# A change to a kernel

A Trainium2 kernel in Tile. Each change is traced through the code before it is run; then its result is given, and at the end why.

## The inputs

From the reference program:

~~~python
kernel_name = 'mk_decoder_postln_d2_seqx_r4_4b9cbd'
~~~

The reference program's inputs, by name, type and shape:

~~~text
x: float32 [8, 256, 256]
ctx_768: float32 [8, 77, 192]
L0_attn_Wq: float32 [256, 256]
L0_attn_Wk: float32 [256, 256]
L0_attn_Wv: float32 [256, 512]
L0_attn_Wg: float32 [256, 512]
L0_attn_gk_w1: float32 [256, 16]
L0_attn_gk_w2: float32 [16, 256]
L0_attn_gk_b2: float32 [256]
L0_attn_g_norm_w: float32 [128]
L0_attn_Wo: float32 [512, 256]
L0_xattn_Wq: float32 [256, 256]
L0_xattn_bq: float32 [256]
L0_xattn_Wkv: float32 [512, 192]
L0_xattn_bkv: float32 [512]
L0_xattn_Wo: float32 [256, 256]
L0_xattn_bo: float32 [256]
L0_ffn_Wg: float32 [256, 8]
L0_ffn_W1: float32 [8, 256, 512]
L0_ffn_W2: float32 [8, 256, 512]
L0_ffn_W3: float32 [8, 512, 256]
L1_attn_Wq: float32 [256, 256]
L1_attn_bq: float32 [256]
L1_attn_Wk: float32 [256, 256]
L1_attn_bk: float32 [256]
L1_attn_Wv: float32 [256, 256]
L1_attn_bv: float32 [256]
L1_attn_Wo: float32 [256, 256]
L1_attn_bo: float32 [256]
L1_xattn_Wq: float32 [256, 256]
L1_xattn_bq: float32 [256]
L1_xattn_Wk: float32 [192, 256]
L1_xattn_bk: float32 [256]
L1_xattn_Wv: float32 [192, 256]
L1_xattn_bv: float32 [256]
L1_xattn_Wo: float32 [256, 256]
L1_xattn_bo: float32 [256]
L1_ffn_gate_w: float32 [8, 256]
L1_ffn_w1: float32 [8, 256, 256]
L1_ffn_b1: float32 [8, 256]
L1_ffn_w2: float32 [8, 256, 256]
L1_ffn_b2: float32 [8, 256]
~~~

## The kernel

This version passes the check below. Parts that the changes do not touch are left out, as marked.

~~~python
from contextlib import ExitStack
import numpy as np
import concourse.bass as bass
import concourse.tile as tile
from concourse import mybir
from concourse._compat import with_exitstack
from concourse.masks import make_identity
F32 = mybir.dt.float32
BF16 = mybir.dt.bfloat16
I32 = mybir.dt.int32
AF = mybir.ActivationFunctionType
ALU = mybir.AluOpType
AX = mybir.AxisListType
PSUM = bass.MemoryType.PSUM
P = 128
B, S, D = 8, 256, 256
NT = B * S
NC = NT // P
NG = NT // 512
KV, DC = 77, 192
H, DH = 16, 16
GH, DV = 4, 128
NE = 8
FF = 512
CAP = int(1.25 * NT / NE)
NB0 = 2 * NT // P + NE - 1
NBS = 2 * NT // P + NE // 2
NS = -(-CAP // P)
NB1 = NE * NS
EPS = 1e-5
BIG = 1e30
LEAST = 1.8048514e-35
WIDTHS = (1, 2, 4, 8, 16, 32, 64, 128)
ORDERED = {mybir.EngineType.PE, mybir.EngineType.Activation, mybir.EngineType.DVE, mybir.EngineType.Pool}
NEAR = 6
@with_exitstack
def decoder_kernel(ctx: ExitStack, tc: tile.TileContext, a, out):
    nc = tc.nc
    cpool = ctx.enter_context(tc.tile_pool(name="const", bufs=1))
    small = ctx.enter_context(tc.tile_pool(name="small", bufs=4))
    ps = ctx.enter_context(tc.tile_pool(name="ps", bufs=8, space=PSUM))
    dram = ctx.enter_context(tc.tile_pool(name="dram", bufs=1, space=bass.MemoryType.DRAM))
    def mm(dst, pairs):
        n = len(pairs)
        for i, (l, r) in enumerate(pairs):
            nc.tensor.matmul(dst, l, r, start=(i == 0), stop=(i == n - 1))
    def load(pool, name, src, shape, pattern=None, eng=None, **kw):
        t = pool.tile(shape, F32, tag=name, name=name)
        (eng or nc.sync).dma_start(out=t, in_=src.rearrange(pattern, **kw) if pattern else src)
        return t
    def load_k(pool, name, src, n, eng=None):
        return load(pool, name, src, [P, src.shape[0] // P, n], "(c p) n -> p c n", p=P, eng=eng)
    def load_192(pool, name, src, n, eng=None):
        t = pool.tile([P, 2, n], F32, tag=name, name=name)
        (eng or nc.sync).dma_start(out=t[:, 0, :], in_=src[0:P, :])
        (eng or nc.sync).dma_start(out=t[0:DC - P, 1, :], in_=src[P:DC, :])
        return t
    def load_row(pool, name, src):
        n = src.shape[0]
        t = pool.tile([P, n], F32, tag=name, name=name)
        nc.gpsimd.dma_start(out=t, in_=src.partition_broadcast(P))
        return t
    def load_col(pool, name, src, eng=None):
        return load(pool, name, src, [P, src.shape[0] // P], "(c p) -> p c", eng, p=P)
    ident = cpool.tile([P, P], F32, tag="ident", name="ident")
    make_identity(nc, ident)
    mhalf = cpool.tile([P, GH], F32, tag="mhalf", name="mhalf")
    nc.gpsimd.memset(mhalf, -0.5)
    ones = cpool.tile([P, P], F32, tag="ones", name="ones")
    nc.gpsimd.memset(ones, 1.0)
    x = cpool.tile([P, NC, D], F32, tag="x", name="x")
    xT = cpool.tile([P, 2, NT], F32, tag="xT", name="xT")
    def load_batch(b):
        nc.sync.dma_start(
            out=x[:, 2 * b:2 * b + 2, :],
            in_=a["x"][S * b:S * (b + 1), :].rearrange("(c p) d -> p c d", p=P),
        )
    load_batch(0)
    def xt(dc, c):
        return xT[:, dc, c * P:(c + 1) * P]
    aw = ctx.enter_context(tc.tile_pool(name="attn_w", bufs=1, reuse_waits="tile"))
    waiting = {}
    def moments(b, y):
        st = small.tile([P, 2, 6], F32, tag="st2", name="st2")
        mv = small.tile([P, 2, 2], F32, tag="mv2", name="mv2")
        rs = small.tile([P, 2], F32, tag="rs2", name="rs2")
        nm = small.tile([P, 2], F32, tag="nm2", name="nm2")
        for c in range(2):
            nc.vector.bn_stats(st[:, c, :], y[:, c, :])
        for c in range(2):
            nc.vector.bn_aggr(mv[:, c, :], st[:, c, :])
        nc.gpsimd.tensor_scalar(rs, mv[:, :, 1], EPS, None, ALU.add)
        nc.gpsimd.tensor_tensor(rs, rs, mhalf[:, 0:2], ALU.pow)
        nc.gpsimd.tensor_scalar(nm, mv[:, :, 0], -1.0, None, ALU.mult)
        nc.gpsimd.tensor_tensor(nm, nm, rs, ALU.mult)
        waiting[b] = y, rs, nm
    def norm(b):
        y, rs, nm = waiting.pop(b)
        for c in range(2):
            nc.scalar.activation(
                x[:, 2 * b + c, :], y[:, c, :], AF.Identity, bias=nm[:, c:c + 1], scale=rs[:, c:c + 1]
            )
    def add_residual(b, p, res, wk):
        y = wk.tile([P, 2, D], F32, tag="y2", name="y2")
        nc.vector.tensor_tensor(y, p, res, ALU.add)
        moments(b, y)
    def keep_rate(n):
        p = ps.tile([P, 512], F32, tag="ps", name="p_none")
        for i in range(n):
            nc.tensor.matmul(p[:, 0:P], ident, ident, start=True, stop=True)
    def turn_batch(b):
        pt = ps.tile([P, 2, 2, P], F32, tag="ps", name="pt_x")
        for c in range(2):
            for dc in range(2):
                nc.tensor.transpose(pt[:, dc, c, :], x[:, 2 * b + c, dc * P:(dc + 1) * P], ident)
        nc.scalar.copy(
            xT[:, :, S * b:S * (b + 1)], pt.rearrange("p k c t -> p k (c t)")
        )
    def round_of(steps, b):
        return [
            (lambda f=f, n=b + ahead, args=args: f(n, *args))
            for f, ahead, *args in steps if 0 <= b + ahead < B
        ]
    def run(calls):
        with tc.manual_schedule(engines=ORDERED):
            for f in calls:
                f()
    def alternate(first, second):
        n, m = len(first), len(second)
        r = [((k + 1) / n, 0, f) for k, f in enumerate(first)] + [((k + 1) / m, 1, f) for k, f in enumerate(second)]
        return [f for _, _, f in sorted(r, key=lambda e: e[:2])]
    def gla(late_loads):
        back = ExitStack()
        bw = back.enter_context(tc.tile_pool(name="gla_bw", bufs=1, side="right", reuse_waits="tile"))
        bk = back.enter_context(tc.tile_pool(name="gla_bk", bufs=2, side="right", reuse_waits="tile"))
        front = ExitStack()
        wp = front.enter_context(tc.tile_pool(name="gla_w", bufs=1, reuse_waits="tile"))
        gp = front.enter_context(tc.tile_pool(name="gla_g", bufs=2, reuse_waits="tile"))
        wk = front.enter_context(tc.tile_pool(name="gla_wk", bufs=2, reuse_waits="tile"))
        w1 = wp.tile([P, 2, 32], F32, tag="w1", name="w1")
        w2 = wp.tile([64, 256], F32, tag="w2", name="w2")
        one = wp.tile([64, 1], F32, tag="one", name="one")
        nc.vector.memset(w1, 0.0)
        nc.vector.memset(w2, 0.0)
        nc.vector.memset(one, 0.0)
        nc.sync.dma_start(
            out=w1[:, :, 0:16], in_=a["L0_attn_gk_w1"].rearrange("(c p) n -> p c n", p=P)
        )
        wq = load_k(wp, "wq", a["L0_attn_Wq"], 256)
        nc.gpsimd.dma_start(out=one[16:17, :], in_=a["c_iota"][0:1, 1:2])
        for i in range(2):
            nc.gpsimd.dma_start(out=w2[32 * i:32 * i + 16, :], in_=a["L0_attn_gk_w2"])
        nc.gpsimd.dma_start(out=w2[16:17, :], in_=a["L0_attn_gk_b2"].unsqueeze(0))
        wkk = load_k(wp, "wkk", a["L0_attn_Wk"], 256)
        gw = load_col(bw, "gw", a["L0_attn_g_norm_w"])
        load_batch(1)
        wv = load_k(wp, "wv", a["L0_attn_Wv"], 512)
        wg = load_k(wp, "wg", a["L0_attn_Wg"], 512)
        near_mask = load(wp, "near", a["c_near"], [P, NEAR, 32], "p (l t) -> p l t", l=NEAR)
        load_batch(2)
        wo = load_k(bw, "wo", a["L0_attn_Wo"], 256)
# ... lines 162 to 164 left out
        def kept(pool, shape, tag, value, n=2):
            r = []
            for i in range(n):
                t = pool.tile(shape, F32, tag=f"{tag}{i}", name=f"{tag}{i}")
                (nc.gpsimd if len(made) % 2 else nc.vector).memset(t, value)
                made.append(t)
                r.append(t)
            return r
        made = []
        halves = {w: kept(wp, [P, S // w, 4], f"halves{w}", 1.0) for w in WIDTHS[:-1]}
        qls, kls, rts, ez = {}, {}, {}, {}
        aTs = kept(bw, [P, 2, 2, P], "aT", 0.0, 4)
        qT, kT, v, gate, bT, po_, on, near_ = {}, {}, {}, {}, {}, {}, {}, {}
        def turn_in(b):
            pt = ps.tile([P, 2, 2, P], F32, tag="ps", name="pt_in")
            for c in range(2):
                for dc in range(2):
                    nc.tensor.transpose(pt[:, dc, c, :], x[:, 2 * b + c, dc * P:(dc + 1) * P], ident)
            nc.scalar.copy(xT[:, :, S * b:S * (b + 1)], pt.rearrange("p k c t -> p k (c t)"))
        def queries_keys(b):
            for name, w, d in (("q", wq, qT), ("k", wkk, kT)):
                d[b] = gp.tile([P, 2, S], F32, tag=name, name=name + "T")
                p = ps.tile([P, 2, S], F32, tag="ps", name="p_" + name)
                for j in range(2):
                    mm(p[:, j, :], [
                        (w[:, dc, j * P:(j + 1) * P], xT[:, dc, S * b:S * (b + 1)]) for dc in range(2)
                    ])
                nc.scalar.activation(
                    d[b].rearrange("p j t -> p (j t)"), p.rearrange("p j t -> p (j t)"),
                    AF.Copy, scale=0.125 if name == "q" else 1.0,
                )
        def low_rank(b):
            p = ps.tile([P, 2, S], F32, tag="ps", name="p_r")
            for dc in range(2):
                mm(p[32 * dc:32 * dc + 32, 0, :], [(w1[:, dc, :], xT[:, dc, S * b:S * (b + 1)])])
            rts[b] = wk.tile([64, S], F32, tag="rt", name="rt")
            nc.scalar.activation(rts[b], p[0:64, 0, :], AF.Identity, bias=one[:, 0:1])
        def decays(b):
            rt = rts.pop(b)
            z = ps.tile([P, 2, S], F32, tag="ps", name="p_z")
            for j in range(2):
                mm(z[:, j, :], [(w2[:, j * P:(j + 1) * P], rt)])
            e = wk.tile([P, 2, S], F32, tag="e", name="e", bufs=1)
            flat = [t.rearrange("p j t -> p (j t)") for t in (e, z)]
            nc.scalar.activation(flat[0], flat[1], AF.Abs)
            nc.scalar.activation(flat[0], flat[0], AF.Exp, scale=-1.0)
            nc.scalar.activation(flat[0], flat[0], AF.Ln, bias=ones[:, 0:1])
            ez[b] = e, z
        def two(b, l):
            return halves[WIDTHS[l]][b % 2][:, :, 1:3]
        def logarithm(b):
            e, z = ez[b]
            nc.vector.scalar_tensor_tensor(e, z, 0.0, e, ALU.min, ALU.subtract)
        def decay(b):
            e, _ = ez.pop(b)
            nc.scalar.activation(
                two(b, 0), e.rearrange("p j t -> p (j t)").rearrange("p (n h) -> p n h", h=2), AF.Exp, scale=1.0 / 16.0
            )
            qls[0, b], kls[1, b] = qT[b], kT[b]
        def levels(b, first, end):
            for l, w in enumerate(WIDTHS[first:end], first):
# ... lines 226 to 230 left out
                for n, d, side in (("q", qls, 1), ("k", kls, 0)):
# ... lines 232 to 235 left out
                    t = d[w, b] = gp.tile([P, 2, P if last else S], F32, tag=f"{n}l{w}", name=f"{n}l{w}")
# ... lines 237 to 248 left out
        def values(b, c):
            if b == B:
                return [lambda: None] * 3
            if c == 0:
                v[b] = bk.tile([P, 2, 512], F32, tag="v", name="v")
            p = ps.tile([P, 512], F32, tag="ps", name="p_v")
            return [
                lambda dc=dc: nc.tensor.matmul(
                    p, xt(dc, 2 * b + c), wv[:, dc, :], start=(dc == 0), stop=(dc == 1)
                ) for dc in range(2)
            ] + [lambda: nc.scalar.copy(v[b][:, c, :], p)]
        def first_values(b, c):
            if b == 0:
                for f in values(b, c):
                    f()
        def gates(b, c):
            if c == 0:
                gate[b] = bk.tile([P, 2, 512], F32, tag="gate", name="gate")
            p = ps.tile([P, 512], F32, tag="ps", name="p_g")
            mm(p, [(xt(dc, 2 * b + c), wg[:, dc, :]) for dc in range(2)])
            nc.scalar.activation(gate[b][:, c, :], p, AF.Silu)
        def near(b, c):
            p = near_[b, c] = [ps.tile([P, 2, NEAR, 32], F32, tag="ps", name="p_near") for _ in range(2)]
# ... lines 272 to 274 left out
            for l in range(NEAR):
# ... lines 276 to 280 left out
                for j in range(2):
                    for i in range(4):
                        ts = slice(c * P + 32 * i, c * P + 32 * i + 32)
                        for h in range(2):
                            r = slice(64 * h, 64 * h + 64)
                            mm(p[h][32 * i:32 * i + 32, j, l, :], [(k[r, j, ts], q[r, j, ts])])
            copy()
        def near_sums(b, c):
            p = near_.pop((b, c))
            m = wk.tile([P, 2, 2, NEAR, 32], F32, tag="m", name="m")
# ... lines 291 to 294 left out
            s = wk.tile([P, 2, 2, 32], F32, tag="s", name="s")
# ... lines 296 to 298 left out
            for i in range(4):
                r = slice(32 * i, 32 * i + 32)
                (nc.gpsimd.tensor_copy if i % 2 else nc.vector.tensor_copy)(aT[r, :, :, r], s[r])
        def far(b, c):
            p = [ps.tile([P, 2, 2, P], F32, tag="ps", name="p_far") for _ in range(2)]
            o = c * P
            for w, s0, s1, t0, t1 in ((64, 0, 64, 64, 128), (32, 0, 64, 32, 64), (32, 64, 128, 96, 128)):
                for j in range(2):
                    for h in range(2):
                        r = slice(64 * h, 64 * h + 64)
                        mm(p[h][s0:s1, 0, j, t0:t1], [
                            (kls[w, b][r, j, o + s0:o + s1], qls[w, b][r, j, o + t0:o + t1])
                        ])
            if c:
                for j in range(2):
                    for h in range(2):
                        r = slice(64 * h, 64 * h + 64)
                        mm(p[h][:, 1, j, :], [(kls[P, b][r, j, :], qls[P, b][r, j, :])])
            aT = aTs[2 * (b % 2) + c]
            for h in range(2):
# ... lines 319 to 321 left out
            if c:
                bT[b] = bk.tile([P, 2, 2, P], F32, tag="bT", name="bT")
                for h in range(2):
                    nc.scalar.copy(bT[b][:, h], p[h][:, 1])
        def outputs(b, c):
            aT = aTs[2 * (b % 2) + c]
            po = ps.tile([P, GH, DV], F32, tag="ps", name="p_o")
            for h in range(GH):
                hv = slice(h * DV, (h + 1) * DV)
                pairs = [(aT[:, h % 2, h // 2, :], v[b][:, c, hv])]
                if c:
                    pairs.append((bT[b][:, h % 2, h // 2, :], v[b][:, 0, hv]))
                mm(po[:, h, :], pairs)
            sq = bk.tile([P, DV], F32, tag="sq", name="sq")
            ss = small.tile([P, GH], F32, tag="ss", name="ss")
            for h in range(GH):
                nc.scalar.activation(sq, po[:, h, :], AF.Square, accum_out=ss[:, h:h + 1])
            nc.gpsimd.tensor_scalar(ss, ss, 1.0 / DV, EPS, ALU.mult, ALU.add)
            nc.gpsimd.tensor_tensor(ss, ss, mhalf, ALU.pow)
            po_[b, c] = po, ss
        def gated(b, c):
            po, ss = po_.pop((b, c))
            on[b, c] = bk.tile([P, GH, DV], F32, tag="on", name="on")
            for h in range(GH):
                nc.vector.scalar_tensor_tensor(
                    on[b, c][:, h, :], po[:, h, :], ss[:, h:h + 1],
                    gate[b][:, c, h * DV:(h + 1) * DV], ALU.mult, ALU.mult,
                )
        def turn(b, c):
            o = on.pop((b, c))
            pt = ps.tile([P, GH, P], F32, tag="ps", name="pt_o")
            for h in range(GH):
                nc.tensor.transpose(pt[:, h, :], o[:, h, :], ident)
            on[b, c, "T"] = oT = bk.tile([P, GH, P], F32, tag="oT", name="oT")
            nc.scalar.copy(oT.rearrange("p h t -> p (h t)"), pt.rearrange("p h t -> p (h t)"))
        def project(b):
            py = ps.tile([P, 2, D], F32, tag="ps", name="p_y")
            for c in range(2):
                oT = on.pop((b, c, "T"))
                mm(py[:, c, :], [(oT[:, h, :], wo[:, h, :]) for h in range(GH)])
            add_residual(b, py, x[:, 2 * b:2 * b + 2, :], bk)
        def project_now(b):
            if b != B - 2:
                project(b)
# ... lines 366 to 394 left out
        def first():
            p = ps.tile([P, 512], F32, tag="ps", name="p_first")
            for i in range(4):
                nc.tensor.transpose(p[:, i * P:(i + 1) * P], ident, ident)
            t = small.tile([P, 1], F32, tag="first", name="first")
            nc.scalar.copy(t, p[:, 0:1])
        run([first])
        for b in range(-2, B - 1):
            run(round_of(steps, b))
            if b == -1:
                nc.gpsimd.tensor_scalar(wo, wo, gw[:, 0:1], None, ALU.mult)
        last = round_of(steps, B - 1)
        n = 9
# ... lines 408 to 410 left out
    def max_buffers(pool):
        r = []
        for i in range(2):
            m = pool.tile([P, 2, 4, 32], BF16, tag=f"mx{i}", name=f"mx{i}", bufs=1)
            nc.gpsimd.memset(m, 0.0)
            r.append(m)
        return r
    class Steps:
        def __init__(self, w, mxs, wk, bk, clamp=None):
            self.wq, self.bq, _, _, _, _, self.wo, self.bo = w
            self.mxs, self.wk, self.bk, self.clamp = mxs, wk, bk, clamp
            self.qT, self.m, self.mT, self.u, self.o, self.y, self.py = {}, {}, {}, {}, {}, {}, {}
        def less(self, b):
            if b not in self.m:
                self.m[b] = self.wk.tile([P, 2, 4, 4], F32, tag="m", name="m")
            return self.m[b]
        def queries(self, b, t):
            if t == 0:
                self.qT[b] = self.wk.tile([P, 2, S], F32, tag="qT", name="qT", bufs=3)
            p = ps.tile([P, S], F32, tag="ps", name="p_q")
            mm(p, [(self.wq[:, dc, t * P:(t + 1) * P], xT[:, dc, S * b:S * (b + 1)]) for dc in range(2)])
            nc.scalar.activation(self.qT[b][:, t, :], p, AF.Identity, bias=self.bq[:, t:t + 1], scale=0.25)
        def parts(self, b):
            m, mx = self.m.pop(b), self.mxs[b % 2]
            if self.clamp is not None:
                nc.vector.tensor_scalar(m, m, -self.clamp, self.clamp - 80.0, ALU.max, ALU.min)
            nc.vector.tensor_copy(mx[:, :, :, 0:4], m)
            nc.vector.tensor_tensor(m, m, mx[:, :, :, 0:4], ALU.subtract)
            nc.vector.tensor_copy(mx[:, :, :, 4:8], m)
            nc.vector.tensor_tensor(mx[:, :, :, 8:12], m, mx[:, :, :, 4:8], ALU.subtract)
        def less_max(self, b):
            mx = self.mxs[b % 2]
            p = ps.tile([P, 2, P], BF16, tag="ps", name="p_mx")
            for c in range(2):
                nc.tensor.transpose(p[:, c, :], mx[:, c].rearrange("p j d -> p (j d)"), identb)
            self.mT[b] = self.wk.tile([P, S], BF16, tag="mT", name="mT")
            nc.scalar.copy(self.mT[b], p.rearrange("p c q -> p (c q)"))
        def shift(self, b, tiles, t, n):
            for a_ in range(2):
                for j in range(4):
                    r = slice(32 * j, 32 * j + 32)
                    nc.tensor.matmul(
                        tiles[j][0:n, a_, :], chosen[r, 2 * t + a_, 0:n], self.mT[b][r, :],
                        start=False, stop=(a_ == 1), skip_group_check=True,
                    )
        def keep(self, b, h, pv):
            if h == 0:
                self.u[b] = self.bk.tile([P, 4, S], F32, tag="u", name="u")
            nc.scalar.copy(
                self.u[b][:, 2 * h:2 * h + 2, :].rearrange("p t q -> p (t q)"),
                pv.rearrange("p t q -> p (t q)"),
            )
        def divide(self, b):
            u = self.u.pop(b)
            o = self.o[b] = self.bk.tile([P, 2, H, DH], F32, tag="o", name="o")
            for c in range(2):
                pt = ps.tile([P, H, 32], F32, tag="ps", name="pt_u")
# ... lines 468 to 472 left out
                rc = small.tile([P, H], F32, tag="rc", name="rc")
# ... lines 474 to 477 left out
        def residual(self, b):
            if self.bo is None:
                self.y[b] = x[:, 2 * b:2 * b + 2, :]
                return
            xb = self.y[b] = self.bk.tile([P, 2, D], F32, tag="xb", name="xb")
            nc.gpsimd.tensor_tensor(
                xb, x[:, 2 * b:2 * b + 2, :], self.bo.unsqueeze(1).broadcast_to([P, 2, D]), ALU.add
            )
        def turn(self, b):
            o = self.o[b]
            pt = ps.tile([P, 2, 2, P], F32, tag="ps", name="pt_o")
            for c in range(2):
                for dc in range(2):
                    nc.tensor.transpose(
                        pt[:, c, dc, :], o[:, c, 8 * dc:8 * dc + 8, :].rearrange("p h d -> p (h d)"), ident
                    )
            oT = self.o[b] = self.bk.tile([P, 2, 2, P], F32, tag="oT", name="oT")
            nc.scalar.copy(oT.rearrange("p c k t -> p (c k t)"), pt.rearrange("p c k t -> p (c k t)"))
        def project(self, b):
            oT = self.o.pop(b)
            py = self.py[b] = ps.tile([P, 2, D], F32, tag="ps", name="p_y")
            for c in range(2):
                mm(py[:, c, :], [(oT[:, c, dc, :], self.wo[:, dc, :]) for dc in range(2)])
        def settle(self, b):
            add_residual(b, self.py.pop(b), self.y.pop(b), self.bk)
    def xcontext(w, ctxT, es):
        wkk, bk, wv, bv = w[2:6]
        kvp = es.enter_context(tc.tile_pool(name="x_kv", bufs=1, reuse_waits="tile"))
        keys = kvp.tile([P, 2, B, 2, KV], F32, tag="keys", name="keys")
        vals = kvp.tile([P, B, H, 32], F32, tag="vals", name="vals")
        nc.gpsimd.memset(vals[:, :, :, DH:32], 1.0)
        def key_part(t, four):
            p = ps.tile([P, 4, KV], F32, tag="ps", name="p_k")
# ... lines 511 to 522 left out
        def value_part(b):
            p = ps.tile([P, D], F32, tag="ps", name="p_v")
            s = slice(b * KV, (b + 1) * KV)
            mm(p[0:KV, :], [(ctxT[:, 0, s], wv[:, 0, :]), (ctxT[0:64, 1, s], wv[0:64, 1, :])])
            nc.vector.tensor_tensor(
                vals[0:KV, b, :, 0:DH],
                p[0:KV, :].rearrange("p (h d) -> p h d", h=H),
                bv[0:KV, :].rearrange("p (h d) -> p h d", h=H), ALU.add,
            )
        def context(b, part):
            if part == 2:
                value_part(b)
            elif b in (0, 2):
                key_part(part, b // 2)
        return context, keys, vals
    def xattn(w, given, clamp, route, es):
        context, keys, vals = given
        wk = es.enter_context(tc.tile_pool(name="x_wk", bufs=2, reuse_waits="tile"))
        st = Steps(w, max_buffers(wk), wk, wk, clamp)
        def maxima(b, c):
            tiles = [ps.tile([P, 4, KV], F32, tag="ps", name="p_s") for _ in range(4)]
            for t in range(2):
                for j in range(4):
                    r = slice(32 * j, 32 * j + 32)
                    mm(tiles[j][:, 2 * t:2 * t + 2, :].rearrange("p a m -> p (a m)"), [(
                        st.qT[b][r, t, c * P:(c + 1) * P],
                        keys[r, t, b, :, :].rearrange("p a m -> p (a m)"),
                    )])
            for j, p in enumerate(tiles):
                nc.vector.tensor_reduce(st.less(b)[:, c, j, :], p, AX.X, ALU.max, negate=True)
        weights = {}
        def weigh(b, t):
            tiles = [ps.tile([P, 2, S], F32, tag="ps", name="p_st") for _ in range(4)]
# ... lines 556 to 563 left out
            e = weights[b, t] = wk.tile([P, 4, 2, S], F32, tag="e", name="e", bufs=2)
# ... lines 565 to 568 left out
        def clip(b, t):
            e = weights[b, t][0:KV]
            nc.vector.tensor_scalar(e, e, LEAST, 1.0, ALU.max, ALU.min)
        def average(b, h):
            pv = ps.tile([P, 2, S], F32, tag="ps", name="p_pv")
            for i in range(2):
                for j in range(4):
                    mm(
                        pv[32 * j:32 * j + 32, i, :],
                        [(vals[0:KV, b, 8 * h + 4 * i + j, :], weights[b, h][0:KV, j, i, :])],
                    )
            st.keep(b, h, pv)
# ... lines 581 to 617 left out
        (store, _), (logits, _), (rank, _) = route(0, 2)[0], route(1, 2)[1], route(2, 2)[1]
# ... lines 619 to 662 left out
    def self_attn(w, masks, bring, add, bias, es, fs):
        wkk, bk, wv, bv = w[2:6]
        tk = es.enter_context(tc.tile_pool(name="s_tk", bufs=2, side="right", reuse_waits="tile"))
        kvp = fs.enter_context(tc.tile_pool(name="s_kv", bufs=1, side="right", reuse_waits="tile"))
        wk = fs.enter_context(tc.tile_pool(name="s_wk", bufs=2, side="right", reuse_waits="tile"))
        st = Steps(w, max_buffers(kvp), wk, tk)
        vals = []
        for i in range(2):
            v = kvp.tile([P, 2, H, 32], F32, tag=f"vals{i}", name=f"vals{i}")
# ... lines 672 to 674 left out
        def keys(b, h):
            if h == 0:
                kTs[b] = wk.tile([P, 2, 2, S], F32, tag="kT", name="kT")
            p = ps.tile([P, S], F32, tag="ps", name="p_k")
            mm(p, [(wkk[:, dc, h * P:(h + 1) * P], xT[:, dc, S * b:S * (b + 1)]) for dc in range(2)])
            for i in range(2):
                nc.scalar.activation(
                    kTs[b][:, h, i, :], p, AF.Identity,
                    bias=bk[:, 2 * i + h:2 * i + h + 1], scale=half[:, i:i + 1],
                )
        def values(b):
            p = ps.tile([P, 2, D], F32, tag="ps", name="p_v")
            for c in range(2):
                mm(p[:, c, :], [(xt(dc, 2 * b + c), wv[:, dc, :]) for dc in range(2)])
            for c in range(2):
                nc.vector.tensor_tensor(
                    vals[b % 2][:, c, :, 0:DH],
                    p[:, c, :].rearrange("p (h d) -> p h d", h=H),
                    bv.rearrange("p (h d) -> p h d", h=H), ALU.add,
                )
        def masked(c, name):
            tiles = [ps.tile([P, 2, S], F32, tag="ps", name=name) for _ in range(4)]
            o = slice((1 - c) * P, (2 - c) * P)
            for j in range(4):
                nc.tensor.matmul(
                    tiles[j][:, :, o], identb, masks[:, c, :].unsqueeze(1).broadcast_to([P, 2, P]),
                    start=True, stop=False, skip_group_check=True,
                )
            return tiles
# ... lines 704 to 716 left out
        def weigh(b, t, c):
            tiles = [ps.tile([P, 2, S], F32, tag="ps", name="p_st") for _ in range(4)]
# ... lines 719 to 727 left out
            for i, p in enumerate(tiles):
                e = wk.tile([P, 2, S], F32, tag="e", name="e", bufs=18)
# ... lines 730 to 737 left out
        def biased(b):
            xb = x[:, 2 * b:2 * b + 2, :]
            nc.gpsimd.tensor_tensor(xb, xb, bias.unsqueeze(1).broadcast_to([P, 2, D]), ALU.add)
        def average(b, h):
            pv = ps.tile([P, 2, S], F32, tag="ps", name="p_pv")
            for i in range(2):
                for j in range(4):
                    mm(pv[32 * j:32 * j + 32, i, :], [
                        (vals[b % 2][:, c, 8 * h + 4 * i + j, :], weights[b, h, j, c][:, i, :])
                        for c in range(2)
                    ])
            st.keep(b, h, pv)
# ... lines 750 to 780 left out
    class Route:
        def __init__(self, layer, wg, pool, work):
            self.layer, self.wg, self.pool, self.work = layer, wg, pool, work
            self.rows = dram.tile([NC, 1 if layer else 2, P, D], F32, tag="rows", name="rows")
# ... lines 785 to 800 left out
        def kept(self, shape, tag, dtype=F32):
            return self.pool.tile([P, *shape], dtype, tag=tag, name=tag)
        def temp(self, shape, tag, dtype=F32, **kw):
            return self.work.tile([P, *shape], dtype, tag=tag, name=tag, **kw)
        def chunks(self, b):
            if b < B - 2:
                return slice(2 * b - 2, 2 * b + 2) if b % 2 else None
            return slice(2 * b, 2 * b + 2)
        def store(self, b):
            for k in range(1 if self.layer else 2):
                nc.sync.dma_start(
                    out=self.rows[2 * b:2 * b + 2, k].rearrange("c p d -> p c d"), in_=x[:, 2 * b:2 * b + 2, :]
                )
        def logits(self, b):
# ... lines 815 to 818 left out
            p = ps.tile([P, 512], F32, tag="ps", name="p_l")
# ... lines 820 to 857 left out
        def count(self, b):
# ... lines 859 to 862 left out
            p = self.p[b] = ps.tile([P, 512], F32, tag="ps", name="p_rank")
# ... lines 864 to 914 left out
        def enter(self, b):
# ... lines 916 to 919 left out
            p = ps.tile([P, 512], F32, tag="ps", name="p_tok")
# ... lines 921 to 928 left out
        def choose(self):
            p = ps.tile([P, 512], F32, tag="ps", name="p_cnt")
# ... lines 931 to 944 left out
        def slots(self):
# ... lines 946 to 952 left out
            p = ps.tile([P, 512], F32, tag="ps", name="p_rank")
# ... lines 954 to 974 left out
            p = ps.tile([P, 512], F32, tag="ps", name="p_tok")
# ... lines 976 to 994 left out
            def places():
                nc.vector.tensor_scalar(none, at, 0.0, 4.0 * NT, ALU.is_lt, ALU.mult)
                nc.vector.tensor_tensor(to, at, none, ALU.add)
            return tok, to, places
        def weigh(self):
# ... lines 1000 to 1004 left out
            pt = ps.tile([P, 512], F32, tag="ps", name="pt_w")
# ... lines 1006 to 1008 left out
            wrows = dram.tile([NT, 1], F32, tag="wrows", name="wrows")
            nc.sync.dma_start(out=wrows.rearrange("(c p) o -> c (p o)", p=P), in_=wT[0:NC, :])
            return wrows
        def plain(self, b):
            moments(b, x[:, 2 * b:2 * b + 2, :])
        def give(self, b):
            y, rs, nm = waiting.pop(b)
            o = self.temp([2, D], "plain", bufs=2)
            for c in range(2):
                nc.scalar.activation(o[:, c, :], y[:, c, :], AF.Identity, bias=nm[:, c:c + 1], scale=rs[:, c:c + 1])
            self.given.append(nc.sync.dma_start(
                out=out[S * b:S * (b + 1), :].rearrange("(c p) d -> p c d", p=P), in_=o
            ))
    def routing(route):
        def steps(i, late):
            return [
                [(lambda b: route().store(b), -late), (lambda b: route().enter(b), -late - 2)],
                [(lambda b: route().count(b), -late - 1), (lambda b: route().logits(b), -late)],
                [(lambda b: route().place(b), -late - 1), (lambda b: route().rank(b), -late)],
                [lambda b: route().plain(b), lambda b: route().give(b)],
            ][i]
        return steps
    def turns(cs):
        return iota[:, 1:1 + 2 * NC].rearrange("p (c k) -> p k c", k=2)[:, :, cs]
    def gather(out, table, index):
        nc.gpsimd.indirect_dma_start(
            out=out, out_offset=None, in_=table,
            in_offset=bass.IndirectOffsetOnAxis(ap=index, axis=0),
        )
    def scatter(table, index, rows, sent):
        s = nc.gpsimd.indirect_dma_start(
            out=table, out_offset=bass.IndirectOffsetOnAxis(ap=index, axis=0), in_=rows, in_offset=None,
        )
        for other in sent:
            tc.declare_no_dep(s.ins, other.ins, reason="no two slots go to one place")
        sent.append(s)
    def load_back(z, rows, sent):
        s = nc.sync.dma_start(out=z, in_=rows)
        for other in sent:
            tc.add_manual_dep(
                s.ins, other.ins.name,
                mybir.DependencyInfo(mybir.DependencyClass.Sync, mybir.DependencyReason.DATA),
                reason="any block may have written these rows",
            )
    def returned(ys, n):
        return ys[0:2 * NT, :].rearrange("(b c k p) d -> b p (c k) d", c=n, k=2, p=P)
    def combine(ys, sent, wgt, wk):
        zs = {}
        def bring(b):
            zs[b] = wk.tile([P, 4, D], F32, tag="z", name="z", bufs=3)
            load_back(zs[b], returned(ys, 2)[b], sent)
        def add(b):
            z = zs.pop(b)
            y = wk.tile([P, 2, D], F32, tag="yc", name="yc")
            for c in range(2):
                n = 2 * b + c
                for k in range(2):
                    nc.vector.scalar_tensor_tensor(
                        y[:, c, :], z[:, 2 * c + k, :], wgt[:, k, n:n + 1], y[:, c, :] if k else x[:, n, :],
                        ALU.mult, ALU.add,
                    )
            moments(b, y)
        return bring, add
    def ffn0(r, w1, w2, w3, ys, dump, meanwhile):
        rows = r.rows.rearrange("c k p d -> (c k p) d")
        with ExitStack() as es:
            es.enter_context(tc.manual_schedule(engines=ORDERED - {mybir.EngineType.Pool}))
            gp = es.enter_context(tc.tile_pool(name="f_g", bufs=1, reuse_waits="tile"))
            entry = ExitStack()
            ep = entry.enter_context(tc.tile_pool(name="f_e", bufs=1, reuse_waits="tile"))
            p = ps.tile([P, 512], F32, tag="ps", name="p_cnt")
            mm(p[:, 0:NE], [(onesb, r.acc[:, NC, :])])
            over = ep.tile([P, NE, NC], F32, tag="over", name="over")
            nb = gp.tile([P, NE], F32, tag="nb", name="nb")
# ... lines 1083 to 1087 left out
            before = ep.tile([P, NE, NE], F32, tag="before", name="before")
            base = gp.tile([P, NE], F32, tag="base", name="base")
            nc.vector.tensor_tensor(before, tri, nb.unsqueeze(1).broadcast_to([P, NE, NE]), ALU.mult)
            nc.vector.tensor_reduce(base, before, AX.X, ALU.add)
            t = ep.tile([P, 2, NC, NE], F32, tag="t", name="t")
            q = gp.tile([P, 2, NC], F32, tag="q", name="q")
# ... lines 1094 to 1099 left out
            pt = ps.tile([P, 512], F32, tag="ps", name="p_tok")
            for k in range(2):
                ob = ep.tile([P, NC, NB0], BF16, tag="ob", name="ob")
                o2 = ep.tile([P, NC, 2, NB0], BF16, tag=f"o2{k}", name="o2")
# ... lines 1104 to 1117 left out
            tf = gp.tile([P, NB0], F32, tag="tf", name="tf")
            tok = gp.tile([P, NB0], I32, tag="tok", name="tok")
            dst = gp.tile([P, NB0], I32, tag="dst", name="dst")
            none = gp.tile([P, NB0], F32, tag="none", name="none")
# ... lines 1122 to 1125 left out
            past = ep.tile([P, NB0, NE], F32, tag="past", name="past")
            be = gp.tile([P, NB0], F32, tag="be", name="be")
            bi = gp.tile([P, NB0], I32, tag="bei", name="bei")
# ... lines 1129 to 1134 left out
            used = gp.tile([P, 1], I32, tag="used", name="used")
# ... lines 1136 to 1138 left out
            wk = es.enter_context(tc.tile_pool(name="f_wk", bufs=3, reuse_waits="tile"))
            def returns():
                nc.vector.scalar_tensor_tensor(none, tf, 0.0, dump, ALU.is_lt, ALU.mult)
                nc.vector.tensor_tensor(dst, tf, none, ALU.add)
                d = gp.tile([P, NC, NE], F32, tag="d", name="d")
                nc.vector.tensor_tensor(d, r.m[:, 0], r.m[:, 1], ALU.subtract)
                nc.vector.tensor_tensor(d, d, r.lg, ALU.mult)
                nc.vector.tensor_reduce(q[:, 0], d, AX.X, ALU.add)
                nc.scalar.activation(wgt[:, 0], q[:, 0], AF.Sigmoid)
                nc.scalar.activation(wgt[:, 1], q[:, 0], AF.Sigmoid, scale=-1.0)
            raw, xgs, ws, hTs, sent = {}, {}, {}, {}, []
            def fetch(i):
                raw[i] = wk.tile([P, D], F32, tag="xg", name="xg", bufs=5)
                gather(raw[i], rows, tok[:, i:i + 1])
            def turn_rows(i):
                g = raw.pop(i)
                pt = ps.tile([P, 512], F32, tag="ps", name="pt_g")
                for dc in range(2):
                    nc.tensor.transpose(pt[:, dc * P:(dc + 1) * P], g[:, dc * P:(dc + 1) * P], ident)
                xgs[i] = wk.tile([P, 2, P], F32, tag="xgT", name="xgT")
                nc.vector.tensor_copy(xgs[i], pt[:, 0:2 * P].rearrange("p (k t) -> p k t", k=2))
            def weights(i):
                w = ws[i] = wk.tile([P, 2, 2 * FF], F32, tag="w", name="w", bufs=2)
                for eng, copy, k, src in (
                    (nc.scalar, nc.scalar.copy, 0, w1), (nc.vector, nc.vector.tensor_copy, 1, w2),
                ):
                    e = eng.value_load(bi[0:1, i:i + 1], min_val=0, max_val=NE - 1)
                    copy(w[:, k, :], src[:, bass.ds(e * (2 * FF), 2 * FF)])
            def hidden(i):
                xg, w = xgs.pop(i), ws.pop(i)
                h = wk.tile([P, FF], F32, tag="h", name="h", bufs=2)
                uv = [ps.tile([P, FF], F32, tag="ps", name="p_" + n) for n in "uv"]
                for k, p in enumerate(uv):
                    for f in range(4):
                        mm(p[:, f * P:(f + 1) * P], [
                            (w[:, k, dc * FF + f * P:dc * FF + (f + 1) * P], xg[:, dc, :]) for dc in range(2)
                        ])
                nc.scalar.activation(h, uv[0], AF.Silu)
                nc.vector.tensor_tensor(h, h, uv[1], ALU.mult)
                hTs[i] = h
            def output(i):
                hT = hTs.pop(i)
                e = nc.tensor.value_load(bi[0:1, i:i + 1], min_val=0, max_val=NE - 1)
                y = ps.tile([P, D], F32, tag="ps", name="p_y")
                for f in range(4):
                    nc.tensor.matmul(
                        y, hT[:, f * P:(f + 1) * P], w3[:, bass.ds(e * (4 * D) + f * D, D)],
                        start=(f == 0), stop=(f == 3),
                    )
                yo = wk.tile([P, D], F32, tag="yo", name="yo")
                nc.vector.tensor_copy(yo, y)
                scatter(ys, dst[:, i:i + 1], yo, sent)
            def blocks(first, end):
                for i in range(first - 4, end + 1):
                    if i == 0:
                        keep_rate(3)
                        returns()
                    if i >= 4 and meanwhile:
                        meanwhile.pop(0)()
                    for f, n in ((fetch, i + 4), (weights, i + 1), (hidden, i), (output, i - 1), (turn_rows, i + 2)):
                        if first <= n < end:
                            f(n)
# ... lines 1201 to 1205 left out
    def ffn1(r, b1, b2, b1r, w1, w2, ys, dump):
        rows = r.rows.rearrange("c k p d -> (c k p) d")
        with ExitStack() as es:
            es.enter_context(tc.manual_schedule(engines=ORDERED - {mybir.EngineType.Pool}))
            gp = es.enter_context(tc.tile_pool(name="m_g", bufs=1, reuse_waits="tile"))
            wk = es.enter_context(tc.tile_pool(name="m_wk", bufs=3, reuse_waits="tile"))
            r.choose()
            unused = gp.tile([P, 1], F32, tag="unused", name="unused")
# ... lines 1214 to 1219 left out
            for i in range(NS):
                own.append(wk.tile([P, D], F32, tag="own", name="own"))
                gather(own[i], rows, tok[:, i:i + 1])
            wrows = r.weigh()
            for i in range(NS):
                wts.append(wk.tile([P, 1], F32, tag="wts", name="wts"))
# ... lines 1226 to 1228 left out
            for i in range(NS):
                p = ps.tile([P, 2, D], F32, tag="ps", name="p_u")
# ... lines 1231 to 1236 left out
            def into(k, i, lT, w):
                for f in range(2):
                    nc.tensor.matmul(
                        sums[i][:, k, :], lT[:, f, :], w[:, bass.ds(e * (2 * D) + f * D, D)],
                        start=False, stop=(f == 1), skip_group_check=True,
                    )
            def turned(t, name):
                pt = ps.tile([P, 512], F32, tag="ps", name="pt_" + name)
                for f in range(2):
                    nc.tensor.transpose(pt[:, f * P:(f + 1) * P], t[:, f * P:(f + 1) * P], ident)
                tT = wk.tile([P, 2, P], F32, tag=name + "T", name=name + "T")
                (nc.scalar.copy if name == "h" else nc.vector.tensor_copy)(
                    tT, pt[:, 0:2 * P].rearrange("p (k t) -> p k t", k=2)
                )
                return tT
# ... lines 1252 to 1256 left out
            for i in range(NS):
                into(0, i, xgT[i], f1)
                hs.append(wk.tile([P, D], F32, tag="h", name="h"))
# ... lines 1260 to 1267 left out
            for i in range(NS):
                y = wk.tile([P, D], F32, tag="y1", name="y1")
                st = small.tile([P, 6], F32, tag="st1", name="st1")
                mv = small.tile([P, 2], F32, tag="mv1", name="mv1")
                rs = small.tile([P, 1], F32, tag="rs1", name="rs1")
# ... lines 1273 to 1289 left out
    def after(s, others):
        for other in others:
            tc.add_manual_dep(
                s.ins, other.ins.name,
                mybir.DependencyInfo(mybir.DependencyClass.Sync, mybir.DependencyReason.DATA),
                reason="it writes the same rows",
            )
    def all_experts(r, b1, b2, w1, w2, ys, dump, rows):
        with ExitStack() as es:
            gp = es.enter_context(tc.tile_pool(name="a_g", bufs=1, reuse_waits="tile"))
            wk = es.enter_context(tc.tile_pool(name="a_wk", bufs=3, reuse_waits="tile"))
# ... lines 1301 to 1306 left out
            src = gp.tile([P, NB1], I32, tag="src", name="src")
            dst = gp.tile([P, NB1], I32, tag="dst", name="dst")
            none = gp.tile([P, NB1], F32, tag="none", name="none")
            at = gp.tile([P, NB1], F32, tag="at", name="at")
            ch = gp.tile([P, NB1], F32, tag="ch", name="ch")
# ... lines 1312 to 1321 left out
            wgt = gp.tile([P, 2, NC], F32, tag="wgt", name="wgt")
            nc.vector.tensor_tensor(r.lg, r.lg, r.keep.unsqueeze(1).broadcast_to([P, NC, NE]), ALU.mult)
            t = gp.tile([P, 2, NC, NE], F32, tag="t", name="t")
# ... lines 1325 to 1328 left out
            for e in range(NE):
                xg = wk.tile([P, 2, NS * P], F32, tag="xgT", name="xgT")
                for i in range(NS):
                    g = wk.tile([P, D], F32, tag="xg", name="xg", bufs=6)
                    gather(g, rows, src[:, NS * e + i:NS * e + i + 1])
                    pt = ps.tile([P, 512], F32, tag="ps", name="pt_g")
# ... lines 1335 to 1339 left out
                hT = wk.tile([P, 2, NS * P], F32, tag="hT", name="hT")
                for f in range(2):
                    u = ps.tile([P, NS * P], F32, tag="ps", name="p_u")
                    mm(u, [(w1[:, e, dc, f * P:(f + 1) * P], xg[:, dc, :]) for dc in range(2)])
                    nc.scalar.activation(hT[:, f, :], u, AF.Silu, bias=b1[:, e, f:f + 1])
                for i in range(NS):
                    y = ps.tile([P, D], F32, tag="ps", name="p_y")
                    yo = wk.tile([P, D], F32, tag="yo", name="yo", bufs=6)
# ... lines 1348 to 1350 left out
            for b in range(B):
                z = wk.tile([P, 4, D], F32, tag="z", name="z")
                load_back(z, returned(ys, 2)[b], sent)
                y = wk.tile([P, 2, D], F32, tag="yc", name="yc")
# ... lines 1355 to 1368 left out
    def attn_weights(pool, n, wide, eng=None):
        lk = load_192 if wide else load_k
        bq = load_col(pool, n + "bq", a[n + "_bq"], eng)
        return (
            load_k(pool, n + "wq", a[n + "_Wq"], D, eng), bq,
            lk(pool, n + "wk", a[n + "_Wk"], D, eng), load_col(pool, n + "bk", a[n + "_bk"], eng),
            lk(pool, n + "wv", a[n + "_Wv"], D, eng), load_row(pool, n + "bv", a[n + "_bv"]),
            load_k(pool, n + "wo", a[n + "_Wo"], D, eng), load_row(pool, n + "bo", a[n + "_bo"]),
        )
    def quarter(w):
        nc.vector.tensor_scalar(w[1], w[1], 0.25, None, ALU.mult)
    def load_experts(t, n, name, chunks):
        for e in range(NE):
            nc.sync.dma_start(
                out=t[:, e * chunks * n:(e + 1) * chunks * n].rearrange("p (k n) -> p k n", k=chunks),
                in_=a[name][e].rearrange("(k p) n -> p k n", p=P),
            )
    ys = dram.tile([2 * NT + P * NB0, D], F32, tag="ys", name="ys")
    right, early = ExitStack(), ExitStack()
    with tc.tile_pool(name="x0_w", bufs=1) as xw:
        lent = {}
        def late_loads():
            lent["ctxT"] = load_192(aw, "ctxT", a["ctx_768"], B * KV)
            w_x0 = attn_weights(xw, "L0_xattn", True)
            lent["tri"] = load(aw, "tri", a["c_tri"], [P, NE, NE], "p (e f) -> p e f", e=NE)
            lent["wg0"] = load_k(aw, "wg0", a["L0_ffn_Wg"], NE)
            lent["wg1"] = load_k(aw, "wg1", a["L1_ffn_gate_w"], NE)
            lent["b1"] = load(aw, "b1", a["L1_ffn_b1"], [P, NE, 2], "e (f p) -> p e f", p=P)
            for n, shape in (("upper", [P, P]), ("iota", [P, P]), ("tid", [P, NC]), ("dump", [P, NB0]),
                             ("half", [P, 2]), ("chosen", [P, 4])):
                lent[n] = load(aw, n, a["c_" + n], shape)
            lent["caps"] = load(aw, "caps", a["c_caps"], [P, 2, 2 * NE], "p (k e) -> p k e", k=2)
            return w_x0
# ... lines 1402 to 1406 left out
        chosen = aw.tile([P, 4, P], BF16, tag="chosenb", name="chosenb")
        nc.vector.tensor_copy(chosen, lent["chosen"].unsqueeze(2).broadcast_to([P, 4, P]))
        identb, onesb, upper, iotab = (
            aw.tile([P, P], BF16, tag=n, name=n) for n in ("identb", "onesb", "upperb", "iotab")
        )
        capb = aw.tile([P, 4 * NE], BF16, tag="capb", name="capb")
# ... lines 1413 to 1417 left out
        with ExitStack() as es:
# ... lines 1419 to 1421 left out
            rp = right.enter_context(tc.tile_pool(name="r0", bufs=1, side="right", reuse_waits="tile"))
            rw = right.enter_context(tc.tile_pool(name="r0_wk", bufs=1, side="right", reuse_waits="tile"))
            r0 = Route(0, wg0, rp, rw)
            f1 = early.enter_context(tc.tile_pool(name="ffn0_w1", bufs=1, side="right", reuse_waits="tile"))
            fw1 = f1.tile([P, NE * 2 * FF], F32, tag="fw1", name="fw1")
            fw2 = f1.tile([P, NE * 2 * FF], F32, tag="fw2", name="fw2")
# ... lines 1428 to 1433 left out
    late = ctx.enter_context(tc.tile_pool(name="late_w", bufs=1, reuse_waits="tile"))
    with tc.tile_pool(name="ffn0_w", bufs=1, side="right", reuse_waits="tile") as fw:
        fw3 = fw.tile([P, NE * 4 * D], F32, tag="fw3", name="fw3")
        load_experts(fw3, D, "L0_ffn_W3", 4)
        masks = late.tile([P, 2, P], BF16, tag="masks", name="masks")
        w_s1, w_x1 = [], []
        def late_load(w, f, n, k, *args):
            return lambda: w.append(f(late, n + k.lower(), a[n + "_" + k], *args))
# ... lines 1442 to 1449 left out
        def last_loads():
            far = load(late, "far", a["c_far"], [P, 2, P], "p (k s) -> p k s", nc.scalar, k=2)
            nc.vector.tensor_copy(masks, far)
            for w in (w_s1, w_x1):
                quarter(w)
# ... lines 1455 to 1457 left out
    with ExitStack() as es:
        ck = right.enter_context(tc.tile_pool(name="c_wk", bufs=2, side="right", reuse_waits="tile"))
# ... lines 1460 to 1474 left out
        rp = right.enter_context(tc.tile_pool(name="r1", bufs=1, side="right", reuse_waits="tile"))
        rw = right.enter_context(tc.tile_pool(name="r1_wk", bufs=2, side="right", reuse_waits="tile"))
        r1 = Route(1, wg1, rp, rw)
        fw = right.enter_context(tc.tile_pool(name="ffn1_w", bufs=1, side="right", reuse_waits="tile"))
        m1 = fw.tile([P, NE, 2, D], F32, tag="m1", name="m1")
        m2 = fw.tile([P, NE, 2, D], F32, tag="m2", name="m2")
# ... lines 1481 to 1484 left out
        b2 = fw.tile([P, NE, D], F32, tag="b2", name="b2")
# ... lines 1486 to 1494 left out
def _constants():
# ... lines 1496 to 1503 left out
    return {
# ... lines 1505 to 1509 left out
        "c_caps": np.ascontiguousarray(np.broadcast_to(np.stack(
            [np.tile(np.arange(NE) * NS * P, 2), np.tile((np.arange(NE) + 1) * NS * P, 2)]
# ... lines 1512 to 1540 left out
def kernel(**inputs):
# ... lines 1542 to 1545 left out
    for name, v in _laid_out(inputs).items():
        arrays[f"in_{name}"] = v
        args[name] = nc.dram_tensor(f"in_{name}", v.shape, mybir.dt.from_np(v.dtype), kind="ExternalInput").ap()
    out = nc.dram_tensor("out_0", (NT, D), F32, kind="ExternalOutput").ap()
# ... lines 1550 to 1554 left out
~~~

## The check

Each version is built for the chip and then run in the instruction-level simulator with its race detector on. The run must end, and the outputs must be finite and agree with the reference within bounds. A version can fail by a data race, a semaphore race, a deadlock, NaN or inf, wrong values, a read of memory that it has not written, or a refusal by the build. The simulator fills memory that was never written with NaN and refuses most reads of bytes that still belong to an earlier tile. Tile gives a tile its slot at its first write; tiles of one tag take their slots in the order in which the code first writes them, while other ready work may be reordered; a deadlock over slots is found when the kernel is built.

## Change 1, to the kernel above

~~~diff
--- before.py
+++ after.py
@@ -138,8 +138,8 @@
         gp = front.enter_context(tc.tile_pool(name="gla_g", bufs=2, reuse_waits="tile"))
         wk = front.enter_context(tc.tile_pool(name="gla_wk", bufs=2, reuse_waits="tile"))
         w1 = wp.tile([P, 2, 32], F32, tag="w1", name="w1")
-        w2 = wp.tile([64, 256], F32, tag="w2", name="w2")
-        one = wp.tile([64, 1], F32, tag="one", name="one")
+        w2 = wp.tile([P, 256], F32, tag="w2", name="w2")
+        one = wp.tile([P, 1], F32, tag="one", name="one")
         nc.vector.memset(w1, 0.0)
         nc.vector.memset(w2, 0.0)
         nc.vector.memset(one, 0.0)
@@ -147,10 +147,18 @@
             out=w1[:, :, 0:16], in_=a["L0_attn_gk_w1"].rearrange("(c p) n -> p c n", p=P)
         )
         wq = load_k(wp, "wq", a["L0_attn_Wq"], 256)
-        nc.gpsimd.dma_start(out=one[16:17, :], in_=a["c_iota"][0:1, 1:2])
         for i in range(2):
-            nc.gpsimd.dma_start(out=w2[32 * i:32 * i + 16, :], in_=a["L0_attn_gk_w2"])
-        nc.gpsimd.dma_start(out=w2[16:17, :], in_=a["L0_attn_gk_b2"].unsqueeze(0))
+            nc.gpsimd.dma_start(out=one[64 * i + 16:64 * i + 17, :], in_=a["c_iota"][0:1, 1:2])
+        for i in range(4):
+            nc.gpsimd.dma_start(
+                out=w2[32 * i:32 * i + 16, i // 2 * P:(i // 2 + 1) * P],
+                in_=a["L0_attn_gk_w2"][:, i // 2 * P:(i // 2 + 1) * P],
+            )
+        for i in range(2):
+            nc.gpsimd.dma_start(
+                out=w2[64 * i + 16:64 * i + 17, i * P:(i + 1) * P],
+                in_=a["L0_attn_gk_b2"].unsqueeze(0)[:, i * P:(i + 1) * P],
+            )
         wkk = load_k(wp, "wkk", a["L0_attn_Wk"], 256)
         gw = load_col(bw, "gw", a["L0_attn_g_norm_w"])
         load_batch(1)
@@ -195,26 +203,28 @@
                 )
         def low_rank(b):
             p = ps.tile([P, 2, S], F32, tag="ps", name="p_r")
-            for dc in range(2):
-                mm(p[32 * dc:32 * dc + 32, 0, :], [(w1[:, dc, :], xT[:, dc, S * b:S * (b + 1)])])
-            rts[b] = wk.tile([64, S], F32, tag="rt", name="rt")
-            nc.scalar.activation(rts[b], p[0:64, 0, :], AF.Identity, bias=one[:, 0:1])
+            for i in range(4):
+                mm(p[32 * i:32 * i + 32, 0, :], [(w1[:, i % 2, :], xT[:, i % 2, S * b:S * (b + 1)])])
+            rts[b] = wk.tile([P, S], F32, tag="rt", name="rt")
+            nc.scalar.activation(rts[b], p[:, 0, :], AF.Identity, bias=one[:, 0:1])
         def decays(b):
             rt = rts.pop(b)
-            z = ps.tile([P, 2, S], F32, tag="ps", name="p_z")
+            z = [ps.tile([P, 512], F32, tag="ps", name="p_z")[:, 0:S] for _ in range(2)]
             for j in range(2):
-                mm(z[:, j, :], [(w2[:, j * P:(j + 1) * P], rt)])
+                mm(z[j], [(w2[64 * j:64 * j + 64, j * P:(j + 1) * P], rt[64 * j:64 * j + 64, :])])
             e = wk.tile([P, 2, S], F32, tag="e", name="e", bufs=1)
-            flat = [t.rearrange("p j t -> p (j t)") for t in (e, z)]
-            nc.scalar.activation(flat[0], flat[1], AF.Abs)
-            nc.scalar.activation(flat[0], flat[0], AF.Exp, scale=-1.0)
-            nc.scalar.activation(flat[0], flat[0], AF.Ln, bias=ones[:, 0:1])
+            flat = e.rearrange("p j t -> p (j t)")
+            for j in range(2):
+                nc.scalar.activation(e[:, j, :], z[j], AF.Abs)
+            nc.scalar.activation(flat, flat, AF.Exp, scale=-1.0)
+            nc.scalar.activation(flat, flat, AF.Ln, bias=ones[:, 0:1])
             ez[b] = e, z
         def two(b, l):
             return halves[WIDTHS[l]][b % 2][:, :, 1:3]
         def logarithm(b):
             e, z = ez[b]
-            nc.vector.scalar_tensor_tensor(e, z, 0.0, e, ALU.min, ALU.subtract)
+            for j in range(2):
+                nc.vector.scalar_tensor_tensor(e[:, j, :], z[j], 0.0, e[:, j, :], ALU.min, ALU.subtract)
         def decay(b):
             e, _ = ez.pop(b)
             nc.scalar.activation(
~~~

### Trace

1. The hunks, in order.
 - Hunk 1: `w2` becomes `[P, 256]` and `one` becomes `[P, 1]`, same tags in `wp`.
 - Hunk 2: the GpSimd loads of `one` go from 1 to 2, of `w2` weights from 2 to 4 (half the columns each), and of the bias row from 1 to 2.
 - Hunk 3, `low_rank`: four matmuls of M=32 into one `p_r` bank; `rt` becomes `[P, S]`; the activation covers 128 partitions.
 - Hunk 3, `decays` and `logarithm`: one `p_z` tile becomes two tiles of tag "ps"; the matmuls contract 64 rows, at 0 or at 64; Abs and the `scalar_tensor_tensor` are split by j.

2. Contents of `one`. `nc.vector.memset(one, 0.0)` now fills 128 partitions. The new loop uses `64 * i + 16`, so partitions 16 and 80 receive `c_iota[0, 1]`, the same DRAM element as before. Its value is set in `_constants`, which is left out, but the element is unchanged. The memset and the DMAs are overlapping writes to one tile, which Tile orders.

3. Contents of `w2`, by hand, with P=128.
 - i=0: rows 0–15, columns 0–127. i=1: rows 32–47, columns 0–127.
 - i=2: rows 64–79, columns 128–255. i=3: rows 96–111, columns 128–255.
 - Bias: i=0 row 16, columns 0–127; i=1 row 80, columns 128–255.
 
 The index `i // 2 * P` is evaluated as (i // 2) * P, giving 0, 0, 128, 128. The source columns match the destination columns. Shapes are [16, 128] on both sides, and [1, 128] for the bias after `unsqueeze(0)[:, ...]`. Everything else is zero from `nc.vector.memset(w2, 0.0)`. The bias rows 16 and 80 lie outside the weight rows, so no DMA overwrites another.

4. Are these DMAs legal? They run from GpSimd between DRAM and SBUF, with no cast and no transpose, dim 0 stepping one partition and the last dim contiguous (512 bytes). A start at partition 80 is a DMA start and not an engine operand. Nothing forbidden appears.

5. `low_rank` by hand for b=0. i=0 writes partitions 0–31 from `w1[:, 0]` and `xT[:, 0]`; i=1 writes 32–63 from index 1; i=2 writes 64–95 from index 0; i=3 writes 96–127 from index 1. Could one start flag damage another group in the same bank? Each `mm` has one pair, so start and stop fall on the same matmul. The Trainium skill's PSUM page gives the cleared region as the bank times the 32-partition quadrants written, and only bits are cleared. Four distinct quadrants therefore stay independent. All four use K=128, so there is no pair of different row tiles in this bank. Output at partition 96 also occurs in `near`, with `32 * i` and i=3.

6. The bias activation. `p[:, 0, :]` is 128 partitions by 256 columns, every one written by the four matmuls; the second half of the bank is not read. `w1[:, :, 16:32]` is zero from its memset, so rows 16–31 and the like are 0 before the bias. After it `rt` row 16 is 1, row 80 is 1 (given `c_iota[0, 1]` as before), and rows 48–63 and 112–127 are zero. Output, input and bias all start at partition 0 and cover 128 rows.

7. `decays` arithmetic. For j=0 the operands are `w2[0:64, 0:128]` and `rt[0:64]`: W2 times the dc 0 part, W2 times the dc 1 part, and the bias. For j=1 they are `w2[64:128, 128:256]` and `rt[64:128]`: the same sum for output columns 128–255. This equals the old product with `w2[:, j * P:(j + 1) * P]`, including one bias addition. The rows of `w2` left at zero (for example 0–63 in columns 128–255) are never used by either matmul. Values agree.

8. Do the two row tiles collide? j=0 occupies array rows 0–63 and j=1 rows 64–127, so they may run concurrently. The PSUM page warns that different row tiles must not write one bank at once, which raises a collision. Here `z = [ps.tile([P, 512], ...)[:, 0:S] for _ in range(2)]` gives two live tiles of 512 × 4 = 2048 bytes, a bank each. Had `z` stayed one tile, columns 0–255 and 256–511 would have shared a bank. The split answers that hazard. Stationary and moving operands start together at 0 or 64, each with 64 rows; `near` does likewise with `slice(64 * h, 64 * h + 64)`.

9. The elementwise chain. Abs writes `e[:, 0, :]` and `e[:, 1, :]` from `z[0]` and `z[1]`, 256 columns each; Exp and Ln then run over `flat`, 512 columns, all just written. `flat` is now a tensor and no longer a list, and both uses are without an index. In `logarithm`, `e[:, j, :]` is both output and second input with equal addresses, and `z[j]` is the only PSUM input, within the one-PSUM-input rule for VectorE. `decay` takes `e, _ = ez.pop(b)`, so a list in the second place is harmless.

10. Later readers of `z`: the printed lines touch `ez` only in `decays`, `logarithm` and `decay`. `e` has `bufs=1` as before, and its readers are in the same order.

11. SBUF space. A tile of 64 partitions reserves its bytes on all 128, so `w2` stays 1024 bytes, `one` 4 bytes and `rt` 1024 bytes per partition. Growth is zero.

12. PSUM slots. "ps" has `bufs=8`, the whole PSUM. Between `decays` and the last read in `logarithm`, two slots are held in place of one. Could the manual order need a ninth? Tiles printed as held across steps in `gla` are `near_` (2, until `near_sums`), `po_` (1 per c, until `gated`) and `z` (now 2). Briefly held are, among others, `far` (2), `p_v`, `p_q`, `p_k`, `pt_o` and `p_y`, one each. Two near, one po, two z and two far make 7; a second `po` makes 8, and an interleaved value tile would make 9. That worst sum needs all of them open at one point in the order. The `steps` list and the interleaving of the last round are left out, so neither a cycle nor its absence follows from printed lines.

13. Does the split alter ordering across engines? Two `z` tiles each carry PE to ScalarE and ScalarE to VectorE dependences through Tile; the last readers are the two `scalar_tensor_tensor` calls, and the slots release after those. No manual dependency names these instructions.

14. Weighing. Values, initial contents, operand positions, banks and space all close. The riskiest new access is the pair of 64-row matmuls in different row tiles, closed by the two-tile line of step 8. The remaining doubt is a slot deadlock from the extra bank in the unprinted step order, which is possible but not shown. The forecast is that the version passes, with deadlock the likeliest alternative.

Verdict before the run: it passes the check (chance of passing: 80 in 100).

### Result

The version passed the check. It also gave the right result on a Trainium2 chip.

## Why change 1 passed

A near version failed with a data race:

~~~text
PsumBankConflict: PSUM bank conflict (core 0): PE WRITE(p_z_257) and the earlier PE WRITE(p_z_257) both use PSUM bank 3, partitions 0-31, and nothing orders them: the earlier instruction is PE instruction #21 and engine PE is only synchronized with PE instructions through #12. PSUM collision: two Tensor Engine matmuls from different row tiles (stationary operands at SBUF partitions 0 and 64, tiling mode 64x128) write the same PSUM bank quadrant (partitions 0-127 and 0-127) without ordering. The PE array runs different row tiles of one tiling mode concurrently; on trn2 this is NRT error 1004 (PSUM_COLLISION) at 4 or more fp32 columns per matmul and silently wrong sums at 1-2 columns.
[cut]
~~~

From that version to this one:

~~~diff
--- before.py
+++ after.py
@@ -210,12 +210,13 @@
         def decays(b):
             rt = rts.pop(b)
-            z = ps.tile([P, 2, S], F32, tag="ps", name="p_z")
+            z = [ps.tile([P, 512], F32, tag="ps", name="p_z")[:, 0:S] for _ in range(2)]
             for j in range(2):
-                mm(z[:, j, :], [(w2[64 * j:64 * j + 64, j * P:(j + 1) * P], rt[64 * j:64 * j + 64, :])])
+                mm(z[j], [(w2[64 * j:64 * j + 64, j * P:(j + 1) * P], rt[64 * j:64 * j + 64, :])])
             e = wk.tile([P, 2, S], F32, tag="e", name="e", bufs=1)
-            flat = [t.rearrange("p j t -> p (j t)") for t in (e, z)]
-            nc.scalar.activation(flat[0], flat[1], AF.Abs)
-            nc.scalar.activation(flat[0], flat[0], AF.Exp, scale=-1.0)
-            nc.scalar.activation(flat[0], flat[0], AF.Ln, bias=ones[:, 0:1])
+            flat = e.rearrange("p j t -> p (j t)")
+            for j in range(2):
+                nc.scalar.activation(e[:, j, :], z[j], AF.Abs)
+            nc.scalar.activation(flat, flat, AF.Exp, scale=-1.0)
+            nc.scalar.activation(flat, flat, AF.Ln, bias=ones[:, 0:1])
             ez[b] = e, z
         def two(b, l):
@@ -223,5 +224,6 @@
         def logarithm(b):
             e, z = ez[b]
-            nc.vector.scalar_tensor_tensor(e, z, 0.0, e, ALU.min, ALU.subtract)
+            for j in range(2):
+                nc.vector.scalar_tensor_tensor(e[:, j, :], z[j], 0.0, e[:, j, :], ALU.min, ALU.subtract)
         def decay(b):
             e, _ = ez.pop(b)
~~~

The risk is in `decays`. The new matmuls contract 64 rows each, with operands `rt[64 * j:64 * j + 64, :]` starting at SBUF partition 0 for j=0 and 64 for j=1, so they sit in two row tiles of the array.

The near version sent both into one `z = ps.tile([P, 2, S], ...)`: 2 × 256 × 4 = 2048 bytes, exactly one PSUM bank. Its run stopped with `PsumBankConflict` between two writes of `p_z_257` in bank 3. The message names the starts 0 and 64 and the mode 64x128, and says the array runs such tiles concurrently.

The rule comes from the message and the Trainium skill's PSUM page: different row tiles must not write one bank at the same time, and disjoint columns do not help. Tile gives two TensorE instructions only queue order within a tensor, which does not cover row tiles.

The passing version writes `z = [ps.tile([P, 512], ...)[:, 0:S] for _ in range(2)]`. Each tile is 512 × 4 = 2048 bytes, so each row tile has its own bank. In the old kernel one `mm` per j read all 64 rows of `rt` from partition 0, so there was a single row tile and sharing the bank was safe.

The same code was run on a chip and was right.

The trace in hindsight. Step 8 decided it: it found the row tiles at 0 and 64 and closed them with the two `z` tiles, which is what the near run confirms.

Step 7 is false where it says the rows of `w2` left at zero "are never used by either matmul". Its example, rows 0–63 of columns 128–255, is right. But the j=0 matmul reads rows 17–31 and 48–63 of columns 0–127, and the j=1 matmul reads rows 81–95 and 112–127 of columns 128–255, all zero from the memset. The sum is unharmed, because the matching rows of `rt` are zero as well.

Step 12 rested on the left-out `steps` list. The pass settles its doubt: the second bank causes no slot deadlock in this order.

To carry over. When a matmul's contraction is cut into pieces of one tiling mode starting at different SBUF partitions, such as 0 and 64, and nothing orders their writes, check that no two row tiles write the same PSUM bank quadrant, as when each writes its own PSUM tile; different columns of one bank are not enough.
